# A change to a kernel

A Trainium2 kernel in raw Bass. Each change is traced through the code before it is run; then its result is given, and at the end why.

## The inputs

From the reference program:

~~~python
kernel_name = 'mk_metaformer_d1_conv_nchw384_r4_fc019b'
~~~

The reference program's inputs, by name, type and shape:

~~~text
x: float32 [1, 96, 48, 48]
L0_conv_w_qkv: float32 [288, 96]
L0_conv_b_qkv: float32 [288]
L0_conv_w_dw: float32 [288, 1, 3, 3]
L0_conv_b_dw: float32 [288]
L0_conv_w_proj: float32 [96, 96]
L0_conv_b_proj: float32 [96]
L0_conv_temperature: float32 [8, 1, 1]
L0_conv_a1: float32 [1]
L0_conv_a2: float32 [1]
L0_conv_a3: float32 [1]
L0_conv_a4: float32 [1]
L0_ffn_gate_w: float32 [96, 4]
L0_ffn_gate_b: float32 [4]
L0_ffn_w1: float32 [4, 96, 384]
L0_ffn_b1: float32 [4, 384]
L0_ffn_w2: float32 [4, 384, 96]
L0_ffn_b2: float32 [4, 96]
~~~

## The kernel

This version passes the check below. Parts that the changes do not touch are left out, as marked.

~~~python
import concourse.bass as bass
from concourse import mybir
from contextlib import ExitStack
F32 = mybir.dt.float32
F32R = mybir.dt.float32r
BF16 = mybir.dt.bfloat16
I32 = mybir.dt.int32
ALU = mybir.AluOpType
ACT = mybir.ActivationFunctionType
AX = mybir.AxisListType
C = 96
IMG = 48
TOK = IMG * IMG
POOL = IMG // 2
PIX = POOL * POOL
PAD = POOL + 2
HEADS = 8
DH = C // HEADS
KEEP = (DH // 2, DH * 2 // 3, DH * 3 // 4, DH * 4 // 5)
E = 4
HID = 4 * C
HT = HID // 128
NH = E * HT
CH = 384
NCH = TOK // CH
TPC = CH // 128
NT = TOK // 128
HALF = NCH // 2
NPAIR = NH // 2
LAG = 2
R_A, R_B, R_D = 1.19462228, 0.8408186804293909, 0.3181392240115599
R_UNIT = 8.297690914887248
R_SQ = 1.0 / R_UNIT ** 2
IDLE = {"start": 21, "softmax": 2}
BY_SCALAR = (1, 3, 5)
FIRST = 6
XT_PARTS = (0, 3, 9, 18)
XP = 5
XW = C + E
GO_PARTS = ((0, 0, 3), (2, 3, 9), (3, 9, 18))
BY_VECTOR_2 = (0, 1, 2, 3, 4, 5, 6, 7, 13, 14, 15, 16, 17)
BY_SCALAR_2 = (8, 9, 10, 11, 12)
SCALAR_TILES = {1: (8, 9), 2: (10, 11, 12)}
TURNS_IN_FIRST = ((), (), (), (1,), (2,), (3, 4))
WHOLE = {0: (0, 1, 2, 3, 4), 1: (), NCH - 1: (4, 5)}
EARLY_WHOLE = len(WHOLE[0]) + len(WHOLE[1])
TURN_ORDER = ((0, 0), (1, 0), (1, 1), (0, 1))
PREFILL = ((3,), (4,), (5, 6, 7, 8, 9, 10, 11, 12, 0, 1, 2, 13, 14, 15, 16, 17))
KEPT = 6
TURN_GATES_AT = 0
SECOND_CHUNK = {1: ((0, 0),), 2: ((0, 1),), 3: ((0, 2), (0, 3)), 4: ((1, 0),), 5: ((1, 1),)}
LAST_LOW_AT = 1
HB = 3
BANK = 512
TB = PIX // C
HP = PIX // 2
P_QKV = 0
P_PROJ = P_QKV + 3 * C
P_GATE = P_PROJ + C
P_DW = P_GATE + E
P_SPLIT = P_DW + 27
P_BDW = P_SPLIT
P_PW = P_BDW + 3
P_BPROJ = P_PW + C
P_TEMP = P_BPROJ + 1
P_A = P_TEMP + 1
P_B2 = P_A + 4
P_END = P_B2 + E
K_ID = 0
K_BLK = K_ID + 128
K_TRI = K_BLK + C
K_CEN = K_TRI + DH * DH
K_END = K_CEN + XW
PAIR_ORDER = ((1, 0), (0, 0), (2, 0), (1, 1), (0, 1), (1, 2), (0, 2), (2, 1), (2, 2))
QKV_ORDER = tuple((g, 2 * h + i) for g, h in PAIR_ORDER for i in range(2))
PAIR_BANK = {pair: (0, 2, 6)[i % 3] for i, pair in enumerate(PAIR_ORDER)}
TURNS_AHEAD = {(1, 0): (0, 1), (1, 2): (2, 3), (0, 3): (4,), (1, 4): (5,)}
K_POOLED = 1 + PAIR_ORDER.index((1, 2))
Q_POOLED = 1 + PAIR_ORDER.index((0, 2))
V_POOLED = len(PAIR_ORDER)
Q_TAPS = 3
KNORM_AT = 8
def finished(q):
    return tuple(e for e in range(E) if (HT * e + HT - 1) // 2 == q)
def gated_now(c, p):
    if is_chunk(c, 0):
        return ()
    if is_chunk(c, 1):
        return SECOND_CHUNK.get(p, ())
    if p < LAG:
        return tuple((c - 1, e) for e in finished(p - LAG + NPAIR))
    return tuple((c, e) for e in finished(p - LAG))
def is_kept(c, e):
    return isinstance(c, int) and c * E + e < KEPT
def is_whole(c, p):
    return isinstance(c, int) and p in WHOLE.get(c, ())
def pairs_until(c, p):
    return (divmod(n, NPAIR) for n in range(c * NPAIR + p + 1))
def splits(c, p):
    if isinstance(c, int):
        return sum(not is_whole(d, q) for d, q in pairs_until(c, p))
    return c * NPAIR + p + 1 - EARLY_WHOLE
def no_split_ahead(c, p):
    return isinstance(c, int) and splits(c, p) < 1
def is_chunk(c, n):
    return isinstance(c, int) and c == n
def build(nc, x, xt, par, b1, w1, w2, const, gbias, gates, out):
    ctx = ExitStack()
    with ctx:
        def sb(name, shape, dt=F32):
            return ctx.enter_context(nc.sbuf_tensor(name, shape, dt))
        def sem(name):
            return ctx.enter_context(nc.semaphore(name))
        psum = ctx.enter_context(nc.psum_tensor("psum", [128, 8 * BANK], F32))
        def bank(b, rows=C, cols=BANK, at=0):
            return psum[0:rows, b * BANK + at:b * BANK + at + cols]
        xs = sb("xs", [C, TOK])
        pars = sb("pars", [C + 1, P_END])
        cst = sb("cst", [128, K_END])
# ... lines 120 to 195 left out
        gop = sqj
        y0 = sb("y0", [C, KEPT * CH])
        yg = sb("yg", [C, E * CH])
        x_in = sem("x_in")
        xt_in = [sem(f"xt_in{i}") for i in range(3)]
# ... lines 201 to 231 left out
        l1_done, gelu_done, h_split, l2_done = sem("l1_done"), sem("gelu_done"), sem("h_split"), sem("l2_done")
        gates_out, gb_in = sem("gates_out"), [sem(f"gb_in{e}") for e in range(E)]
        gb0_in = [sem(f"gb0_in{i}") for i in range(2)]
        y_gated, acc_done = sem("y_gated"), sem("acc_done")
        y0_done = sem("y0_done")
        last_l2, last_gated, last_sum = sem("last_l2"), sem("last_gated"), sem("last_sum")
        gcompared = sem("gcompared")
        out_done = sem("out_done")
        block = ctx.enter_context(nc.Block())
        def padded(g):
            return pooled[:, g * PAD * PAD:(g + 1) * PAD * PAD].rearrange("p (a b) -> p a b", b=PAD)
        def tap(g, t, r0=0, rows=POOL):
            dy, dx = divmod(t, 3)
            return padded(g)[:, r0 + dy:r0 + dy + rows, dx:dx + POOL]
        def by_tile(t):
            return t[:, :].rearrange("p (t e) -> p t e", e=E)
        def per_expert(t):
            return t[:, :].unsqueeze(2).broadcast_to([128, NT, E])
        def grid(ap):
            return ap.rearrange("p (a b) -> p a b", b=POOL)
        def turn_bank(i, c):
            if i == 0:
                return 4 + c % 2
            return 5 - c % 2 if c else 2
        def x2_tile(k, n=C, at=0):
            b, t = (7, k) if k < TPC else (4 + (k - TPC) // XP, (k - TPC) % XP)
            return bank(b, 128, n, at=t * XW + at)
        def bank_tiles(b):
            return range(TPC) if b == 7 else range(TPC + (b - 4) * XP, TPC + (b - 3) * XP)
        def wait_normalised(engine, tiles):
            for order, which in ((BY_VECTOR_2, "by_vector"), (BY_SCALAR_2, "by_scalar")):
                last = max((order.index(k) + 1 for k in tiles if k in order), default=0)
                if last:
                    engine.wait_ge(ln[1][which], last)
        def tap_of(t, ap, b):
            dy, dx = divmod(t, 3)
            r = b * POOL // 2 + dy
            return ap[:, :].rearrange("p (a b) -> p a b", b=PAD)[:, r:r + POOL // 2, dx:dx + POOL]
        def x2_views(ap, c):
            px = CH // 4
            xv = cols(xs, c).rearrange("p (n f) -> p n f", f=4)
            return xv, cols(ap, c, px).unsqueeze(2).broadcast_to([C, px, 4])
        def xt_part(i):
            return slice(XT_PARTS[i] * C, XT_PARTS[i + 1] * C)
        def last_half(b):
            return slice(TOK - CH + b * CH // 2, TOK - CH + (b + 1) * CH // 2)
        def cols(ap, c, n=CH):
            return ap[:, bass.ds(c * n, n)]
        @block.sync
        def _(sp):
            for i in range(3):
                sp.dma_start(xT[:, xt_part(i)], xt[:, xt_part(i)]).then_inc(xt_in[i], 16)
            sp.wait_ge(xt_in[2], 16)
            sp.dma_start(w1s[0:C, :].rearrange("p (e h) -> p e h", e=E),
                         w1.rearrange("e d h -> d e h")).then_inc(w1_in, 16)
            sp.dma_start(w1s[C:C + 1, :], b1).then_inc(w1_in, 16)
            sp.dma_start(w2s[:, :].rearrange("p (j d) -> p j d", d=C),
                         w2.rearrange("e (t p) d -> p (e t) d", p=128)).then_inc(w2_in, 16)
            sp.dma_start(xs[:, :], x).then_inc(x_in, 16)
            sp.dma_start(gbs[:, :], gbias).then_inc(gbias_in, 16)
            sp.wait_ge(gT_copied, 1)
            sp.dma_start(gates.rearrange("e (t p) -> t e p", p=128), gateT[:, :]).then_inc(gates_out, 16)
            sp.wait_ge(gates_out, 16)
            for i in range(2):
                sp.dma_start(gb0[:, 2 * i * CH:2 * (i + 1) * CH].rearrange("p (e n) -> p e n", n=CH),
                             gates[2 * i:2 * i + 2, 0:CH].partition_broadcast(C)).then_inc(gb0_in[i], 16)
            for c in range(1, NCH + 1):
                if c < NCH:
                    for e in range(E):
                        if c > 1:
                            sp.wait_ge(y_gated, (c - 1) * E + e + 1)
                        sp.dma_start(cols(gb, e), gates[e, c * CH:(c + 1) * CH].partition_broadcast(C)).then_inc(gb_in[e], 16)
                if c < NCH:
                    sp.wait_ge(acc_done, c * E)
                    sp.dma_start(out[:, (c - 1) * CH:c * CH], cols(xs, c - 1)).then_inc(out_done, 16)
            for b in range(2):
                sp.wait_ge(last_sum, b + 1)
                sp.dma_start(out[:, last_half(b)], xs[:, last_half(b)]).then_inc(out_done, 16)
            sp.wait_ge(out_done, 16 * (NCH + 1))
        @block.gpsimd
        def _(pool):
            def low(dst, src, hi, done):
                return pool.tensor_tensor(dst, src, hi.bitcast(F32), ALU.subtract).then_inc(done, 1)
            pool.memset(pooled[:, :], 0.0).then_inc(ones_set, 1)
            pool.wait_ge(ones_set, 1)
            pool.memset(go[C:C + 1, :], 1.0).then_inc(go_set, 1)
            pool.wait_ge(go_set, 1)
            pool.wait_ge(par_in, 32)
            pool.wait_ge(dw_split, 1)
            low(dw_lo[:, :], pars[0:C, P_DW:P_DW + 27], dw_hi[:, :], dw_split)
            pool.wait_ge(dw_split, 2)
            pool.wait_ge(ident_in, 16)
            def low_diagonal(t):
                pool.tensor_scalar(diag_lo[:, t * C:(t + 1) * C], ident[0:C, 0:C],
                                   dw_lo[:, 9 + t:10 + t].bitcast(F32), None, ALU.mult).then_inc(diag_set, 1)
            for t in range(9):
                low_diagonal(t)
            for t in range(Q_TAPS, 9):
                pool.tensor_scalar(qd_lo[:, t * C:(t + 1) * C], ident[0:C, 0:C],
                                   dw_lo[:, t:t + 1].bitcast(F32), None, ALU.mult).then_inc(qd_set, 1)
            pool.wait_ge(ln[0]["by_vector"], NT - 3 * len(BY_SCALAR))
            pool.wait_ge(w_high, 1)
            low(w1_lo[:, :], w1s[:, :], w1_hi[:, :], w_split)
            pool.wait_ge(w_high, 2)
            low(w2_lo[:, :], w2s[:, :], w2_hi[:, :], w_split)
            pool.wait_ge(kp_split, 1)
            low(kp_lo[:, :], pooled[:, PAD * PAD:2 * PAD * PAD], kp_hi[:, :], kp_split)
            pool.wait_ge(qp_split, 1)
            low(qp_lo[:, :], pooled[:, 0:PAD * PAD], qp_hi[:, :], qp_split)
            pool.wait_ge(x_in, 16)
            pool.wait_ge(x2_prefilled, 1)
            pool.wait_ge(proj_ready, 2)
            pool.wait_ge(raw_taken, 2)
            for c in range(NCH):
                if c == HALF:
                    pool.wait_ge(gate_done, 1)
                xv, pv = x2_views(pr, c)
                pool.tensor_tensor(xv, xv, pv, ALU.add).then_inc(x2_ready, 1)
            pool.wait_ge(x2_ready, NCH)
            for c in range(NCH):
                for e in range(E if c < NCH - 1 else E - 1):
                    pool.wait_ge(y_gated, c * E + e + 1)
                    if e:
                        pool.wait_ge(acc_done, c * E + e)
                    pool.tensor_tensor(cols(xs, c), cols(xs, c), cols(yg, e), ALU.add).then_inc(acc_done, 1)
        @block.scalar
        def _(act):
            act.dma_start(pars[0:C, :], par[0:C, :]).then_inc(par_in, 16)
            act.dma_start(pars[C:C + 1, :], par[C:C + 1, :]).then_inc(par_in, 16)
            act.dma_start(cst[:, 0:K_BLK], const[:, 0:K_BLK]).then_inc(ident_in, 16)
            act.dma_start(cst[:, K_BLK:], const[:, K_BLK:]).then_inc(cst_in, 16)
            act.wait_ge(par_in, 32)
            act.activation(dw_hi[:, :], pars[0:C, P_DW:P_DW + 27], ACT.Copy).then_inc(dw_split, 1)
            act.wait_ge(go_set, 1)
            act.activation(xn_lo[C:C + 1, :], go[C:C + 1, :], ACT.Copy, scale=0.0).then_inc(lastrow_set, 1)
            act.wait_ge(ident_in, 16)
            for t in range(9):
                w = P_DW + 9 + t
                act.activation(diag_hi[:, t * C:(t + 1) * C], ident[0:C, 0:C], ACT.Copy,
                               scale=pars[0:C, w:w + 1]).then_inc(diag_set, 1)
            def normalise(c):
                act.wait_ge(ln[0]["rstd"], 1 if c * TPC < FIRST else 2)
                for k in range(c * TPC, (c + 1) * TPC):
                    act.activation(xnT[:, k * C:(k + 1) * C], xT[:, k * C:(k + 1) * C], ACT.Identity,
                                   scale=seed[:, k:k + 1], bias=nmr[:, k:k + 1]).then_inc(ln[0]["by_scalar"], 1)
            def normalise_x2(k):
                act.activation(xnT[:, k * C:(k + 1) * C], x2_tile(k), ACT.Copy,
                               scale=seed[:, k:k + 1]).then_inc(ln[1]["by_scalar"], 1)
            def copy_turned(c):
                act.wait_ge(ln[0]["turned"], c + 1)
                act.activation(cols(go, c)[0:C], bank(turn_bank(0, c), cols=CH), ACT.Copy).then_inc(xn_copied, 1)
            def take_high(c):
                act.wait_ge(ln[1]["turned"], c + 1)
                act.activation(cols(xn_hi, c)[0:C], bank(turn_bank(1, c), cols=CH), ACT.Copy).then_inc(ln[1]["hi"], 1)
# ... lines 386 to 419 left out
            for b in range(2):
                act.activation(khat[:, b * HP:(b + 1) * HP], qkc[:, PIX + b * HP:PIX + (b + 1) * HP], ACT.Copy,
                               scale=rnorm[:, 1:2]).then_inc(khat_ready, 1)
            for i, (g, b) in enumerate(TURN_ORDER):
                    act.wait_ge(qkT_done, i + 1)
                    act.activation(qkT[:, g * PIX + b * HP:g * PIX + (b + 1) * HP],
                                   bank(2 + 4 * g + b, cols=HP), ACT.Copy).then_inc(qkT_copied, 1)
            act.wait_ge(nmax_done, 1)
            act.activation(ex[:, :], sc[:, :], ACT.Exp, bias=nmax[:, 0:1]).then_inc(exp_done, 1)
            for n, (b, t0, t1) in enumerate(GO_PARTS):
                act.wait_ge(av_done, n + 1)
                px = (t1 - t0) * 32
# ... lines 432 to 437 left out
            def projection(b):
                act.wait_ge(proj_done, b + 1)
                act.activation(pr[:, b * HP:(b + 1) * HP], bank(1 + 2 * b, cols=HP), ACT.Identity,
                               bias=pars[0:C, P_BPROJ:P_BPROJ + 1]).then_inc(proj_ready, 1)
# ... lines 442 to 444 left out
            def gelu(c, p):
# ... lines 446 to 448 left out
                if is_whole(c, p):
                    if not (is_chunk(c, 0) and p < HB):
                        act.wait_ge(l2_done, 2 * (c * NPAIR + p - HB + 1))
                    act.activation(cols(h_whole, p % HB, 2 * CH).rearrange("p (j n) -> p j n", n=CH), src,
                                   ACT.Gelu).then_inc(gelu_done, 1)
                    return
                if not no_split_ahead(c, p - 2):
                    act.wait_ge(h_split, splits(c, p - 2))
                act.wait_ge(l2_done, 2 * (c * NPAIR + p - HB + 1))
# ... lines 458 to 460 left out
            def take_gates():
                act.wait_ge(gT_done, 1)
                act.activation(gateT[:, :], bank(4, NT * E, 128), ACT.Copy).then_inc(gT_copied, 1)
            def keep_outputs(c, q):
                for e in finished(q):
                    if c * E + e < KEPT:
                        act.wait_ge(l2_done, c * NH + (e + 1) * HT)
                        act.activation(cols(y0, c * E + e), bank(7 - e % 2, cols=CH), ACT.Identity,
                                       bias=pars[0:C, P_B2 + e:P_B2 + e + 1]).then_inc(y0_done, 1)
            def chunk(c):
                for p in range(NPAIR):
                    if is_chunk(c, 1) and p == TURN_GATES_AT:
                        take_gates()
                    gelu(c, p)
                    if is_chunk(c, 0):
                        if p == 1:
                            act.wait_ge(raw_taken, 2)
                        for k in SCALAR_TILES.get(p, ()):
                            normalise_x2(k)
                        for d in TURNS_IN_FIRST[p]:
                            take_high(d)
                        if p == 3:
                            act.wait_ge(gsub_done, 1)
                            act.activation(ge[:, :], gs[:, :], ACT.Tanh, scale=0.5).then_inc(gexp_done, 1)
                    if (is_chunk(c, 0) or is_chunk(c, 1)) and p >= LAG:
                        keep_outputs(c, p - LAG)
                    if is_chunk(c, 1):
                        if p == TURN_GATES_AT + 1:
                            take_high(5)
                        if p < LAG:
                            keep_outputs(0, p - LAG + NPAIR)
            chunk(0)
            chunk(1)
            with act.Fori(2, NCH - 1) as c:
                chunk(c)
            chunk(NCH - 1)
        @block.vector
        def _(dve):
            chain = [0]
            def link(ins, beside=None, step=0):
                chain[0] += 1
                ins.then_inc(dve_chain, 1)
                if beside:
                    beside(step)
                dve.wait_ge(dve_chain, chain[0])
            def rsqrt(y, v, nh, t, u, beside=None, out=None, factor=None):
                dve.tensor_scalar(nh, v, -0.5, None, ALU.mult)
                link(dve.tensor_scalar(y.bitcast(I32), v.bitcast(I32), -0.5, 1595932665.0, ALU.mult, ALU.add),
                     beside, 1)
                link(dve.tensor_tensor(t, y, y, ALU.mult), beside, 2)
                link(dve.tensor_tensor(t, t, nh, ALU.mult), beside, 3)
                dve.scalar_tensor_tensor(y, t, R_A, y, ALU.add, ALU.mult)
                link(dve.scalar_tensor_tensor(u, t, R_A, t, ALU.add, ALU.mult), beside, 4)
                if factor is not None:
                    dve.tensor_tensor(out, y, factor, ALU.mult)
                link(dve.scalar_tensor_tensor(t, t, R_A, u, ALU.add, ALU.mult), beside, 5)
                link(dve.scalar_tensor_tensor(u, t, R_B, t, ALU.add, ALU.mult), beside, 6)
                y = y if out is None else out
                return dve.scalar_tensor_tensor(y, u, R_D, y, ALU.add, ALU.mult)
            def low_from_bank(c):
                dve.wait_ge(ln[1]["hi"], c + 1)
                dve.tensor_tensor(cols(xn_lo, c)[0:C], bank(turn_bank(1, c), cols=CH),
                                  cols(xn_hi, c)[0:C].bitcast(F32), ALU.subtract).then_inc(ln[1]["lo"], 1)
            def split(c, p):
                n = c * NPAIR + p
                dve.wait_ge(gelu_done, n + 1)
                dve.wait_ge(l2_done, 2 * (n - HB + 1))
                h = cols(hf, p % 2, 2 * CH)
                hi, lo = cols(h_hi, p % HB, 2 * CH), cols(h_lo, p % HB, 2 * CH)
                dve.tensor_tensor(lo, h, hi.bitcast(F32), ALU.subtract).then_inc(h_split, 1)
            def second_norm():
                moments = mv[:, :].rearrange("p (t k) -> p t k", k=2)
                done = ln[1]["stats"]
                def statistics(k):
                    dve.wait_ge(x2T_done, k + 1 if k == TPC - 1 else (k + XP - TPC) // XP * XP + TPC)
                    dve.bn_stats(stats[:, k * 6:(k + 1) * 6], x2_tile(k)).then_inc(done, 1)
                def normalise(k):
                    dve.tensor_scalar(xnT[:, k * C:(k + 1) * C], x2_tile(k), seed[:, k:k + 1], None,
                                      ALU.mult).then_inc(ln[1]["by_vector"], 1)
                def scale(z, beside):
                    for k in range(z.start, z.stop):
                        dve.wait_ge(done, k + 1)
                        ins = dve.bn_aggr(mv[:, 2 * k:2 * k + 2], stats[:, k * 6:(k + 1) * 6])
                    link(ins, beside, 0)
                    link(dve.tensor_scalar(var[:, z], moments[:, z, 1], 1e-5, R_SQ, ALU.add, ALU.mult))
                    return rsqrt(seed[:, z], var[:, z], nhalf[:, z], newton[:, z], newton2[:, z], beside)
                def beside_first(step):
                    if step >= 2:
                        statistics(TPC + step - 2)
# ... lines 550 to 571 left out
            def first_norm():
                moments = mv[:, :].rearrange("p (t k) -> p t k", k=2)
                done = ln[0]["stats"]
                def statistics(k):
                    if k in XT_PARTS:
                        dve.wait_ge(xt_in[XT_PARTS.index(k)], 16)
                    dve.bn_stats(stats[:, k * 6:(k + 1) * 6], xT[:, k * C:(k + 1) * C]).then_inc(done, 1)
                def normalise(k):
                    dve.tensor_scalar(xnT[:, k * C:(k + 1) * C], xT[:, k * C:(k + 1) * C], mv[:, 2 * k:2 * k + 1],
                                      seed[:, k:k + 1], ALU.subtract, ALU.mult).then_inc(ln[0]["by_vector"], 1)
                def scale(z, beside):
                    for k in range(z.start, z.stop):
                        dve.wait_ge(done, k + 1)
                        ins = dve.bn_aggr(mv[:, 2 * k:2 * k + 2], stats[:, k * 6:(k + 1) * 6])
                    link(ins, beside, 0)
                    link(dve.tensor_scalar(var[:, z], moments[:, z, 1], 1e-6, R_SQ, ALU.add, ALU.mult))
                    link(rsqrt(seed[:, z], var[:, z], nhalf[:, z], newton[:, z], newton2[:, z], beside))
                    dve.scalar_tensor_tensor(nmr[:, z], moments[:, z, 0], -1.0, seed[:, z], ALU.mult,
                                             ALU.mult).then_inc(ln[0]["rstd"], 1)
                def beside_first(step):
                    statistics(FIRST + step)
# ... lines 593 to 600 left out
                for c in (2, 4):
                    for k in range(c * TPC, (c + 1) * TPC):
                        normalise(k)
                    if c == 2:
                        pool(1, 0)
            def pool(g, h):
                dve.wait_ge(qkv_done, 1 + QKV_ORDER.index((g, 2 * h + 1)))
                b = PAIR_BANK[g, h]
                src = psum[0:C, b * BANK:(b + 2) * BANK].rearrange("p (c n) -> p c n", n=BANK)[:, :, 0:CH].rearrange(
                    "p c (a b f) -> p c a b f", b=POOL, f=4)
                dst = padded(g)[:, 1 + 8 * h:9 + 8 * h, 1:1 + POOL].rearrange("p (c a) b -> p c a b", c=2)
                dve.tensor_reduce(dst, src, AX.X, ALU.max).then_inc(pool_done, 1)
            dve.memset(idle_b[:, :].bitcast(F32), 0.0).then_inc(idle_set, 1)
            dve.memset(xn_hi[C:C + 1, :].bitcast(F32), 1.0).then_inc(lastrow_set, 1)
            dve.wait_ge(ones_set, 1)
            first_norm()
            for g, h in PAIR_ORDER[1:]:
                pool(g, h)
            dve.wait_ge(pool_done, V_POOLED)
            def whole_tap(g, t, first, o, done):
                w = pars[0:C, P_DW + 9 * g + t:P_DW + 9 * g + t + 1]
                if first:
                    return dve.tensor_scalar(grid(o), tap(g, t), w, pars[0:C, P_BDW + g:P_BDW + g + 1], ALU.mult,
                                             ALU.add)
                dve.wait_ge(done, t)
                return dve.scalar_tensor_tensor(grid(o), tap(g, t), w, grid(o), ALU.mult, ALU.add)
            def v_tap(t):
                whole_tap(2, t, t == 0, vc[:, :], vtap_done).then_inc(vtap_done if t < 8 else v_ready, 1)
            for t in range(KNORM_AT):
                if t < Q_TAPS:
                    whole_tap(0, t, t == 0, qpart[:, :], qtap_done).then_inc(qtap_done, 1)
                v_tap(t)
            def v_beside(step):
                if KNORM_AT + step < 9:
                    v_tap(KNORM_AT + step)
            dve.wait_ge(ssq_done, 2)
            link(dve.tensor_scalar(n2[:, 1:2], ssq[:, 1:2], ssq[:, 3:4], 1e-24 * R_SQ, ALU.add, ALU.max), v_beside, 0)
            rsqrt(rnorm[:, 1:2], n2[:, 1:2], n2h[:, 1:2], n2t[:, 1:2], n2u[:, 1:2], v_beside).then_inc(knorm_done, 1)
            dve.wait_ge(qtap_done, Q_TAPS)
            for b in range(2):
                dve.wait_ge(qmm_done, b + 1)
                q = qkc[:, b * HP:(b + 1) * HP]
                dve.tensor_tensor(q, bank(b, cols=HP), qpart[:, b * HP:(b + 1) * HP],
                                  ALU.add).then_inc(qconv_done, 1)
                dve.wait_ge(qconv_done, b + 1)
                ins = dve.scalar_tensor_tensor(sqj[:, b * HP:(b + 1) * HP], q, R_SQ, q, ALU.mult, ALU.mult,
                                               accum_out=ssq[:, 2 * b:2 * b + 1])
            link(ins)
            link(dve.tensor_scalar(n2[:, 0:1], ssq[:, 0:1], ssq[:, 2:3], 1e-24 * R_SQ, ALU.add, ALU.max))
            link(rsqrt(rnorm[:, 0:1], n2[:, 0:1], n2h[:, 0:1], n2t[:, 0:1], n2u[:, 0:1], out=rqt[:, :],
                       factor=pars[0:C, P_TEMP:P_TEMP + 1]))
            dve.wait_ge(score_done, 1)
            link(dve.scalar_tensor_tensor(sc_blk[:, :], bank(1, cols=C), rqt[:, 0:1], cst[0:C, K_BLK:K_BLK + C],
                                          ALU.mult, ALU.mult))
            link(dve.tensor_reduce(sc[:, :], sc_blk[:, :].rearrange("p (h d) -> p d h", d=DH), AX.X, ALU.add))
            dve.tensor_reduce(nmax[:, :], sc[:, :], AX.X, ALU.max, negate=True).then_inc(nmax_done, 1)
            other = sc[:, :].unsqueeze(1).broadcast_to([C, DH, DH])
            own = sc[:, :].unsqueeze(2).broadcast_to([C, DH, DH])
            sq3 = lambda t: t[:, :].rearrange("p (i j) -> p i j", j=DH)
            link(dve.tensor_tensor(sq3(ahead), other, own, ALU.subtract))
            link(dve.tensor_tensor(above[:, :], ahead[:, :], cst[0:C, K_TRI:K_TRI + DH * DH], ALU.is_gt))
            link(dve.tensor_reduce(rank[:, :], sq3(above), AX.X, ALU.add))
            dve.wait_ge(exp_done, 1)
            for i, k in enumerate(KEEP):
                ins = dve.scalar_tensor_tensor(kept[:, i * DH:(i + 1) * DH], rank[:, :], float(k), ex[:, :],
                                               ALU.is_lt, ALU.mult, accum_out=ksum[:, i:i + 1])
# ... lines 667 to 670 left out
            link(dve.tensor_tensor(by_k(scaled), by_k(kept), coef[:, :].unsqueeze(2).broadcast_to([C, 4, DH]),
                                   ALU.mult))
            link(dve.tensor_reduce(att[:, :], scaled[:, :].rearrange("p (k d) -> p d k", d=DH), AX.X, ALU.add))
            dve.tensor_tensor(att_blk[:, :].rearrange("p (h d) -> p h d", d=DH),
                              att[:, :].unsqueeze(1).broadcast_to([C, HEADS, DH]),
# ... lines 676 to 679 left out
            def scores_less_maximum():
                dve.wait_ge(gbias_in, 16)
                dve.wait_ge(raw_taken, 2)
                link(dve.tensor_tensor(by_tile(gs), by_tile(gs), gbs[:, :].unsqueeze(1).broadcast_to([128, NT, E]),
                                       ALU.add))
                link(dve.tensor_reduce(gm[:, :], by_tile(gs), AX.X, ALU.max))
                dve.tensor_tensor(by_tile(gs), by_tile(gs), per_expert(gm), ALU.subtract).then_inc(gsub_done, 1)
            def compare_experts():
                dve.wait_ge(gsub_done, 1)
                g4 = gcmp[:, :].rearrange("p (t i j) -> p t i j", i=E, j=E)
                other = by_tile(gs).unsqueeze(2).broadcast_to([128, NT, E, E])
                own = by_tile(gs).unsqueeze(3).broadcast_to([128, NT, E, E])
                link(dve.tensor_tensor(g4, other, own, ALU.is_gt))
                for i in range(1, E):
                    dve.tensor_tensor(g4[:, :, i, 0:i], other[:, :, i, 0:i], own[:, :, i, 0:i],
                                      ALU.is_ge).then_inc(gcompared, 1)
                dve.wait_ge(gcompared, E - 1)
                dve.tensor_reduce(grank[:, :], g4, AX.X, ALU.add).then_inc(gcompared, 1)
            def weigh_experts():
                dve.wait_ge(gcompared, E)
                dve.wait_ge(gexp_done, 1)
                dve.tensor_scalar(gs[:, :], ge[:, :], -1.0, 1.0, ALU.mult, ALU.add)
                link(dve.tensor_scalar(ge[:, :], ge[:, :], 1.0, None, ALU.add))
                link(dve.reciprocal(gs[:, :], gs[:, :]))
                link(dve.tensor_tensor(ge[:, :], ge[:, :], gs[:, :], ALU.mult))
                dve.tensor_reduce(gm[:, :], by_tile(ge), AX.X, ALU.add)
                link(dve.scalar_tensor_tensor(gate[:, :], grank[:, :], 2.0, ge[:, :], ALU.is_lt, ALU.mult))
                link(dve.tensor_reduce(gsum[:, :], by_tile(gate), AX.X, ALU.add))
                link(dve.scalar_tensor_tensor(gm[:, :], gm[:, :], 1e-9, gsum[:, :], ALU.mult, ALU.add))
                link(dve.reciprocal(gsum[:, :], gm[:, :]))
                dve.tensor_tensor(by_tile(gate), by_tile(gate), per_expert(gsum), ALU.mult).then_inc(gate_done, 1)
            def output(c, e):
                if is_chunk(c, 0):
                    dve.wait_ge(gb0_in[e // 2], 16)
                else:
                    dve.wait_ge(gb_in[e], 16 * c)
                if not is_chunk(c, 0):
                    dve.wait_ge(acc_done, (c - 1) * E + e + 1)
                if is_kept(c, e):
                    dve.wait_ge(y0_done, c * E + e + 1)
                    dve.tensor_tensor(cols(yg, e), cols(y0, c * E + e), cols(gb0 if c == 0 else gb, e),
                                      ALU.mult).then_inc(y_gated, 1)
                else:
                    dve.wait_ge(l2_done, c * NH + (e + 1) * HT)
                    dve.scalar_tensor_tensor(cols(yg, e), bank(7 - e % 2, cols=CH),
                                             pars[0:C, P_B2 + e:P_B2 + e + 1], cols(gb, e),
                                             ALU.add, ALU.mult).then_inc(y_gated, 1)
            def chunk(c):
                for p in range(NPAIR):
                    if not is_whole(c, p):
                        split(c, p)
                    if is_chunk(c, 1) and p == LAST_LOW_AT:
                        low_from_bank(5)
                    for d, e in gated_now(c, p):
                        output(d, e)
            second_norm()
            scores_less_maximum()
            low_from_bank(1)
            compare_experts()
            low_from_bank(2)
            weigh_experts()
            low_from_bank(3)
            low_from_bank(4)
            split(0, NPAIR - 1)
            chunk(1)
            with dve.Fori(2, NCH - 1) as c:
                chunk(c)
            chunk(NCH - 1)
            output(NCH - 1, E - 2)
            dve.wait_ge(gb_in[E - 1], 16 * (NCH - 1))
            dve.wait_ge(acc_done, (NCH - 1) * E)
            for b in range(2):
                y = cols(yg, E - 1)[:, b * CH // 2:(b + 1) * CH // 2]
                dve.wait_ge(last_l2, b + 1)
                dve.scalar_tensor_tensor(y, bank(6 - 2 * b, cols=CH // 2), pars[0:C, P_B2 + E - 1:P_B2 + E],
                                         cols(gb, E - 1)[:, b * CH // 2:(b + 1) * CH // 2],
                                         ALU.add, ALU.mult).then_inc(last_gated, 1)
                if b == 0:
                    dve.wait_ge(acc_done, NCH * E - 1)
                dve.wait_ge(last_gated, b + 1)
                dve.tensor_tensor(xs[:, last_half(b)], xs[:, last_half(b)], y, ALU.add).then_inc(last_sum, 1)
        @block.tensor
        def _(pe):
            def idle(n, b):
                for _ in range(n):
                    pe.matmul(bank(b, 128), idle_b[:, 0:128], idle_b[:, :], start=True, stop=True)
            def turn_back(i, c):
                if i == 0:
                    if c >= 2:
                        pe.wait_ge(xn_copied, c - 1)
                else:
                    wait_normalised(pe, range(c * TPC, (c + 1) * TPC))
                    if c in (1, 2):
                        wait_normalised(pe, bank_tiles(turn_bank(1, c)))
                    elif c >= 3:
                        pe.wait_ge(ln[1]["lo"], c - 1)
                    if c == NCH - 1:
                        pe.wait_ge(gT_copied, 1)
                which = "by_scalar" if c in BY_SCALAR else "by_vector"
                ahead = sum((d in BY_SCALAR) == (c in BY_SCALAR) for d in range(c)) * TPC
                for t in range(TPC):
                    k = c * TPC + t
                    if i == 0:
                        pe.wait_ge(ln[0][which], ahead + t + 1)
                    ins = pe.transpose(bank(turn_bank(i, c), cols=128, at=t * 128), xnT[:, k * C:(k + 1) * C], ident)
                ins.then_inc(ln[i]["turned"], 1)
            def three(o, w_hi, w_lo, m_hi, m_lo, start=True, stop=True):
                pe.matmul(o, w_hi, m_hi, start=start, stop=False)
                pe.matmul(o, w_lo, m_hi, start=False, stop=False)
                return pe.matmul(o, w_hi, m_lo, start=False, stop=stop)
# ... lines 790 to 796 left out
            pe.wait_ge(go_set, 1)
            for i, (g, c) in enumerate(QKV_ORDER):
                for d in TURNS_AHEAD.get((g, c), ()):
                    turn_back(0, d)
                pe.wait_ge(xn_copied, c + 1)
# ... lines 802 to 805 left out
                elif i == 5:
                    pe.wait_ge(wx_set, 2)
                if i % 2 == 0 and i >= 6:
                    pe.wait_ge(pool_done, i // 2 - 2)
                w = slice(P_QKV + g * C, P_QKV + (g + 1) * C)
                pe.matmul(bank(PAIR_BANK[g, c // 2] + c % 2, cols=CH), pars[:, w], cols(go, c),
                          start=True, stop=True).then_inc(qkv_done, 1)
            def conv(at, taps, w_hi, w_lo, p_hi, p_lo, split, done):
                for b in range(2):
                    for t in taps:
                        d = slice(t * C, (t + 1) * C)
                        pe.matmul(bank(at + b, cols=HP), w_hi[:, d], tap_of(t, p_hi, b), start=(t == taps[0]),
                                  stop=False)
                        pe.matmul(bank(at + b, cols=HP), w_lo[:, d], tap_of(t, p_hi, b), start=False, stop=False)
                    pe.wait_ge(split, 2)
                    for t in taps:
                        ins = pe.matmul(bank(at + b, cols=HP), w_hi[:, t * C:(t + 1) * C], tap_of(t, p_lo, b),
                                        start=False, stop=(t == 8))
                    ins.then_inc(done, 1)
            pe.wait_ge(xn_copied, NCH)
            pe.wait_ge(diag_set, 18)
            pe.wait_ge(kp_split, 1)
# ... lines 828 to 832 left out
            def turn(g, b):
                for t in range(TB // 2):
                    at = b * HP + t * C
                    src = khat[:, at:at + C] if g else qkc[:, at:at + C]
                    ins = pe.transpose(bank(2 + 4 * g + b, cols=C, at=t * C), src, ident[0:C, 0:C])
                ins.then_inc(qkT_done, 1)
            def prefill(tiles):
                for k in tiles:
                    ins = pe.matmul(x2_tile(k, XW), xs[:, k * 128:(k + 1) * 128], cst[0:C, K_CEN:K_END],
                                    start=k in (0, TPC, TPC + XP, TPC + 2 * XP), stop=False, skip_group_check=True)
                return ins
# ... lines 844 to 846 left out
            def scores(b):
                for j in range(b * TB // 2, (b + 1) * TB // 2):
                    ins = pe.matmul(bank(1, cols=C), qkT[:, j * C:(j + 1) * C],
                                    qkT[:, PIX + j * C:PIX + (j + 1) * C], start=(j == 0), stop=(j == TB - 1))
                return ins
            for g, b in TURN_ORDER[:3]:
                pe.wait_ge(khat_ready if g else qconv_done, b + 1)
                turn(g, b)
            prefill(PREFILL[0])
# ... lines 856 to 871 left out
            pe.wait_ge(go_set, 1)
            for n, (b, t0, t1) in enumerate(GO_PARTS):
                pe.wait_ge(gelu_o, n + 1)
                for k in range(t0, t1):
                    pe.matmul(x2_tile(k, XW), go[:, k * 128:(k + 1) * 128], wx[:, :], start=False, stop=True,
                              skip_group_check=True).then_inc(x2T_done, 1)
            def projection(b):
                pe.matmul(bank(1 + 2 * b, cols=HP), pars[0:C, P_PROJ:P_PROJ + C], gop[:, b * HP:(b + 1) * HP],
                          start=True, stop=True).then_inc(proj_done, 1)
# ... lines 881 to 884 left out
            def turn_gates():
                pe.wait_ge(gate_done, 1)
                pe.wait_ge(ln[1]["lo"], 4)
                pe.transpose(bank(4, NT * E, 128), gate[:, :], ident).then_inc(gT_done, 1)
# ... lines 889 to 891 left out
            def opening_products():
                for high in (True, False):
                    if not high:
                        pe.wait_ge(ln[1]["lo"], 1)
                    for j in range(2):
                        w = slice(j * 128, (j + 1) * 128)
                        o = bank(j, 128, CH)
                        if high:
                            if j == 1:
                                pe.wait_ge(proj_ready, 1)
                            pe.matmul(o, w1_hi[:, w], cols(xn_hi, 0), start=True, stop=False)
                            pe.matmul(o, w1_lo[:, w], cols(xn_hi, 0), start=False, stop=False)
                        else:
                            ins = pe.matmul(o, w1_hi[:, w], cols(xn_lo, 0), start=False, stop=True)
                ins.then_inc(l1_done, 1)
            def first_product(c, p):
                for j in (2 * p, 2 * p + 1):
                    if is_chunk(c, 1) and j == 2 * TURN_GATES_AT + 1:
                        turn_gates()
                    w = slice(j * 128, (j + 1) * 128)
                    ins = three(bank(2 * (p % 2) + j % 2, 128, CH), w1_hi[:, w], w1_lo[:, w], cols(xn_hi, c),
                                cols(xn_lo, c))
                ins.then_inc(l1_done, 1)
            def output_bank_free(c, e):
                if is_chunk(c, 0) and e < 2:
                    wait_normalised(pe, bank_tiles(7 - e))
                    pe.wait_ge(raw_taken, 1)
                    return
                if is_kept(c, e - 2):
                    pe.wait_ge(y0_done, c * E + e - 1)
                else:
                    pe.wait_ge(y_gated, c * E + e - 1)
            def second_product(c, q):
                if is_whole(c, q):
                    pe.wait_ge(gelu_done, c * NPAIR + q + 1)
                else:
                    pe.wait_ge(h_split, splits(c, q))
                for j in (2 * q, 2 * q + 1):
                    e, t = divmod(j, HT)
                    if t == 0:
                        output_bank_free(c, e)
                    o = bank(7 - e % 2, cols=CH)
                    w = slice(j * C, (j + 1) * C)
                    at = (q % HB) * 2 * CH + (j % 2) * CH
                    if is_whole(c, q):
                        ins = pe.matmul(o, w2s[:, w], h_whole[:, at:at + CH], start=(t == 0), stop=(t == HT - 1))
                    else:
                        ins = three(o, w2_hi[:, w], w2_lo[:, w], h_hi[:, at:at + CH], h_lo[:, at:at + CH],
                                    start=(t == 0), stop=(t == HT - 1))
                    ins.then_inc(l2_done, 1)
            def chunk(c):
                for p in range(NPAIR):
                    if not (is_chunk(c, 0) and p < 2):
                        pe.wait_ge(gelu_done, c * NPAIR + p - 1)
                    if p == 0 and isinstance(c, int) and c:
                        pe.wait_ge(ln[1]["hi"], c + 1)
                        pe.wait_ge(ln[1]["lo"], c + 1)
                    if is_chunk(c, 0) and p == 1:
                        pe.wait_ge(proj_ready, 2)
                    if is_chunk(c, 0) and p == 0:
                        opening_products()
                    else:
                        first_product(c, p)
                    if is_chunk(c, 0):
                        for d in TURNS_IN_FIRST[p]:
                            turn_back(1, d)
                    if is_chunk(c, 1) and p == TURN_GATES_AT + 1:
                        turn_back(1, 5)
                    if p >= LAG:
                        second_product(c, p - LAG)
                    elif not is_chunk(c, 0):
                        second_product(c - 1, p - LAG + NPAIR)
            chunk(0)
            chunk(1)
            pe.wait_ge(ln[1]["lo"], NCH)
            with pe.Fori(2, NCH - 1) as c:
                chunk(c)
            chunk(NCH - 1)
            def last_product(j, b, at):
                return pe.matmul(bank(6 - 2 * b, cols=CH // 2), w2s[:, j * C:(j + 1) * C],
                                 h_whole[:, at + b * CH // 2:at + (b + 1) * CH // 2],
                                 start=(j == NH - HT), stop=(j == NH - 1))
            q = NPAIR - LAG
            at = (q % HB) * 2 * CH
            pe.wait_ge(gelu_done, NCH * NPAIR - 1)
            j = 2 * q
            pe.matmul(bank(7, cols=CH), w2s[:, j * C:(j + 1) * C], h_whole[:, at:at + CH],
                      start=False, stop=True).then_inc(l2_done, 1)
            output_bank_free(NCH - 1, E - 1)
            for b in range(2):
                last_product(j + 1, b, at + CH)
            at = ((q + 1) % HB) * 2 * CH
            pe.wait_ge(gelu_done, NCH * NPAIR)
            for b in range(2):
                last_product(j + 2, b, at)
                last_product(j + 3, b, at + CH).then_inc(last_l2, 1)
def _constants():
    import numpy as np
    k = np.zeros((128, K_END), np.float32)
    k[:, K_ID:K_ID + 128] = np.eye(128)
    k[:C, K_BLK:K_BLK + C] = np.kron(np.eye(HEADS), np.ones((DH, DH)))
    k[:C, K_CEN:K_CEN + C] = np.eye(C) - 1.0 / C
    k[:, K_TRI:K_TRI + DH * DH] = -np.finfo(np.float32).tiny * np.tril(np.ones((DH, DH)), -1).reshape(-1)
    return k
def kernel(x, L0_conv_w_qkv, L0_conv_b_qkv, L0_conv_w_dw, L0_conv_b_dw, L0_conv_w_proj, L0_conv_b_proj,
           L0_conv_temperature, L0_conv_a1, L0_conv_a2, L0_conv_a3, L0_conv_a4,
           L0_ffn_gate_w, L0_ffn_gate_b, L0_ffn_w1, L0_ffn_b1, L0_ffn_w2, L0_ffn_b2):
    import numpy as np
    import concourse.bacc as bacc
    from concourse import mybir as mb
    from concourse.bass_utils import run_bass_kernel_spmd as run
    f = lambda a: np.ascontiguousarray(np.asarray(a))
    xp = f(f(x).reshape(C, POOL, 2, POOL, 2).transpose(0, 1, 3, 2, 4)).reshape(C, TOK)
# ... lines 1005 to 1013 left out
    par[:C, P_TEMP] = np.repeat(f(L0_conv_temperature).reshape(-1), DH)
    for i, a in enumerate((L0_conv_a1, L0_conv_a2, L0_conv_a3, L0_conv_a4)):
        par[:C, P_A + i] = f(a)[0]
    par[:C, P_B2:P_B2 + E] = f(L0_ffn_b2).T
    arrays = {
# ... lines 1019 to 1025 left out
        "gbias": np.tile(f(L0_ffn_gate_b).reshape(1, E), (128, 1)),
    }
    nc = bacc.Bacc("TRN2", target_bir_lowering=False, num_devices=1)
    args = [nc.dram_tensor(n, a.shape, mb.dt.float32, kind="ExternalInput").ap() for n, a in arrays.items()]
    gates = nc.dram_tensor("gates", (E, TOK), mb.dt.float32, kind="Internal").ap()
    out = nc.dram_tensor("out", (C, TOK), mb.dt.float32, kind="ExternalOutput").ap()
# ... lines 1032 to 1036 left out
~~~

## The check

Each version is built for the chip and then run in the instruction-level simulator with its race detector on. The run must end, and the outputs must be finite and agree with the reference within bounds. A version can fail by a data race, a semaphore race, a deadlock, NaN or inf, wrong values, a read of memory that it has not written, or a refusal by the build. The simulator fills memory that was never written with NaN and refuses most reads of bytes that still belong to an earlier tile.

## Change 1, to the kernel above

~~~diff
--- before.py
+++ after.py
@@ -46,9 +46,13 @@
 EARLY_WHOLE = len(WHOLE[0]) + len(WHOLE[1])
 TURN_ORDER = ((0, 0), (1, 0), (1, 1), (0, 1))
 PREFILL = ((3,), (4,), (5, 6, 7, 8, 9, 10, 11, 12, 0, 1, 2, 13, 14, 15, 16, 17))
-KEPT = 6
+KEPT = E
 TURN_GATES_AT = 0
-SECOND_CHUNK = {1: ((0, 0),), 2: ((0, 1),), 3: ((0, 2), (0, 3)), 4: ((1, 0),), 5: ((1, 1),)}
+GATED_EARLY = {(1, 2): ((0, 0),), (1, 3): ((1, 0),), (1, 4): ((1, 1),), (1, 5): ((0, 1),),
+               (2, 0): ((1, 2),), (2, 1): ((1, 3),), (2, 2): ((0, 2),), (2, 3): ((2, 0),), (2, 4): ((2, 1),),
+               (2, 5): ((0, 3),)}
+FIRST_GATED = tuple(o for at in sorted(GATED_EARLY) for o in GATED_EARLY[at]) + ((2, 2), (2, 3))
+SENT_AT = {3: (1,), 4: (0, 2), 5: (3,), 6: (4,)}
 LAST_LOW_AT = 1
 HB = 3
 BANK = 512
@@ -83,13 +87,19 @@
 def finished(q):
     return tuple(e for e in range(E) if (HT * e + HT - 1) // 2 == q)
 def gated_now(c, p):
-    if is_chunk(c, 0):
-        return ()
-    if is_chunk(c, 1):
-        return SECOND_CHUNK.get(p, ())
+    if isinstance(c, int) and c < 3:
+        return GATED_EARLY.get((c, p), ())
     if p < LAG:
         return tuple((c - 1, e) for e in finished(p - LAG + NPAIR))
     return tuple((c, e) for e in finished(p - LAG))
+def gated_until(c, e):
+    if isinstance(c, int) and c < 3:
+        return FIRST_GATED.index((c, e)) + 1
+    return c * E + e + 1
+def slot_before(c, e):
+    if isinstance(c, int) and c < 3:
+        return max((n + 1 for n, o in enumerate(FIRST_GATED[:FIRST_GATED.index((c, e))]) if o[1] == e), default=0)
+    return (c - 1) * E + e + 1
 def is_kept(c, e):
     return isinstance(c, int) and c * E + e < KEPT
 def is_whole(c, p):
@@ -299,11 +309,11 @@
                 if c < NCH:
                     for e in range(E):
                         if c > 1:
-                            sp.wait_ge(y_gated, (c - 1) * E + e + 1)
+                            sp.wait_ge(y_gated, gated_until(c - 1, e))
                         sp.dma_start(cols(gb, e), gates[e, c * CH:(c + 1) * CH].partition_broadcast(C)).then_inc(gb_in[e], 16)
-                if c < NCH:
-                    sp.wait_ge(acc_done, c * E)
-                    sp.dma_start(out[:, (c - 1) * CH:c * CH], cols(xs, c - 1)).then_inc(out_done, 16)
+                for d in SENT_AT.get(c, ()):
+                    sp.wait_ge(acc_done, gated_until(d, E - 1))
+                    sp.dma_start(out[:, d * CH:(d + 1) * CH], cols(xs, d)).then_inc(out_done, 16)
             for b in range(2):
                 sp.wait_ge(last_sum, b + 1)
                 sp.dma_start(out[:, last_half(b)], xs[:, last_half(b)]).then_inc(out_done, 16)
@@ -348,12 +358,12 @@
                 xv, pv = x2_views(pr, c)
                 pool.tensor_tensor(xv, xv, pv, ALU.add).then_inc(x2_ready, 1)
             pool.wait_ge(x2_ready, NCH)
-            for c in range(NCH):
-                for e in range(E if c < NCH - 1 else E - 1):
-                    pool.wait_ge(y_gated, c * E + e + 1)
-                    if e:
-                        pool.wait_ge(acc_done, c * E + e)
-                    pool.tensor_tensor(cols(xs, c), cols(xs, c), cols(yg, e), ALU.add).then_inc(acc_done, 1)
+            order = FIRST_GATED + tuple((c, e) for c in range(3, NCH) for e in range(E))
+            for n, (c, e) in enumerate(order[:-1]):
+                pool.wait_ge(y_gated, n + 1)
+                if n:
+                    pool.wait_ge(acc_done, n)
+                pool.tensor_tensor(cols(xs, c), cols(xs, c), cols(yg, e), ALU.add).then_inc(acc_done, 1)
         @block.scalar
         def _(act):
             act.dma_start(pars[0:C, :], par[0:C, :]).then_inc(par_in, 16)
@@ -713,8 +723,8 @@
                     dve.wait_ge(gb0_in[e // 2], 16)
                 else:
                     dve.wait_ge(gb_in[e], 16 * c)
-                if not is_chunk(c, 0):
-                    dve.wait_ge(acc_done, (c - 1) * E + e + 1)
+                if not isinstance(c, int) or slot_before(c, e):
+                    dve.wait_ge(acc_done, slot_before(c, e))
                 if is_kept(c, e):
                     dve.wait_ge(y0_done, c * E + e + 1)
                     dve.tensor_tensor(cols(yg, e), cols(y0, c * E + e), cols(gb0 if c == 0 else gb, e),
@@ -742,7 +752,8 @@
             low_from_bank(4)
             split(0, NPAIR - 1)
             chunk(1)
-            with dve.Fori(2, NCH - 1) as c:
+            chunk(2)
+            with dve.Fori(3, NCH - 1) as c:
                 chunk(c)
             chunk(NCH - 1)
             output(NCH - 1, E - 2)
@@ -917,10 +928,11 @@
                     wait_normalised(pe, bank_tiles(7 - e))
                     pe.wait_ge(raw_taken, 1)
                     return
-                if is_kept(c, e - 2):
-                    pe.wait_ge(y0_done, c * E + e - 1)
+                d, f = (c, e - 2) if e >= 2 else (c - 1, e + 2)
+                if is_kept(d, f):
+                    pe.wait_ge(y0_done, d * E + f + 1)
                 else:
-                    pe.wait_ge(y_gated, c * E + e - 1)
+                    pe.wait_ge(y_gated, gated_until(d, f))
             def second_product(c, q):
                 if is_whole(c, q):
                     pe.wait_ge(gelu_done, c * NPAIR + q + 1)
@@ -964,7 +976,8 @@
             chunk(0)
             chunk(1)
             pe.wait_ge(ln[1]["lo"], NCH)
-            with pe.Fori(2, NCH - 1) as c:
+            chunk(2)
+            with pe.Fori(3, NCH - 1) as c:
                 chunk(c)
             chunk(NCH - 1)
             def last_product(j, b, at):
~~~

### Trace

1. The diff, hunk by hunk.
 - Constants: `KEPT` goes 6 to 4. `SECOND_CHUNK` becomes `GATED_EARLY`, with `FIRST_GATED` and `SENT_AT` new.
 - Helpers: `gated_now` uses the table for Python-int c below 3. `gated_until` and `slot_before` are new.
 - sync: counts of `y_gated` before the `gb` reloads, and the time and `acc_done` count of each `out` DMA from `xs`.
 - gpsimd: the accumulation order over `xs` and `yg`.
 - vector: the `acc_done` wait before a write of `cols(yg, e)`; chunk 2 is unrolled and the loop starts at 3.
 - tensor: the wait that frees bank 7 or 6 (`y0_done` or `y_gated`); chunk 2 is unrolled and the loop starts at 3.

2. The order of gating. `sorted(GATED_EARLY)` plus the tail gives positions 1 to 12: (0,0), (1,0), (1,1), (0,1), (1,2), (1,3), (0,2), (2,0), (2,1), (0,3), (2,2), (2,3). `finished` gives e0 at q=1, e1 at 2, e2 at 4, e3 at 5. The vector queue emits the first ten in chunks 1 and 2. Loop trip c=3 emits (c-1,2) at p=0 and (c-1,3) at p=1, which are (2,2) and (2,3). It then emits (3,0) at p=3 and (3,1) at p=4. The `y_gated` increments therefore match gpsimd's `order`, whose 24 entries less one give 23 additions, the count that the tail awaits as `NCH * E - 1`.

3. Does each `gb` reload wait for its last reader? Chunk 2 loads wait for 2, 3, 5, 6, exactly the positions of (1,0) to (1,3). Chunk 3 loads wait for 8, 9, 11, 12, matching (2,0) to (2,3). Chunk 4 waits for 13 to 16. Chunk 0 reads only `gb0`, since all four of its outputs are kept. Each reload also follows a reader that waited for the previous `gb_in[e]` count, so 16*c cannot be filled by a later DMA.

4. The stores. At c=3, chunk 1 waits for `acc_done` 6; its additions are 2, 3, 5, 6. At c=4, chunk 0 waits for 10 and chunk 2 for 12. At c=5, chunk 3 waits for 16; at c=6, chunk 4 waits for 20. Five stores and two halves make 7 times 16, equal to the final wait of 16*(NCH+1). Nothing adds to those columns afterwards.

5. Bank release on the tensor engine.
 - (1,0) and (1,1) wait for `y0_done` 3 and 4, covering (0,2) and (0,3).
 - (1,2) waits for `y_gated` 2 and (1,3) for 3. (2,0), (2,1) wait for 5, 6; (2,2) waits for 8.
 - (2,3) starts at j=9 in q=4, thus inside loop trip c=3 at p=0, with c-1 a register expression. It waits for 2*4+1+1 = 10; (2,1) is position 9, so this is one more than needed.
 Could that 10 block? Position 10 is (0,3), emitted by the vector queue at (2,5), after `split(2,5)`. That split needs `gelu_done` 18 and `l2_done` 30, both supplied by tensor work in chunk 2. No cycle arises. Trip c=3 then waits for 11 before (3,0) and 12 before (3,1), both exact.

6. Kept outputs. Scalar evacuates (0,0) to (0,3), `y0_done` reaches 4, and `y0` holds 4*CH columns; the largest index read is 3. (1,0) and (1,1) now come straight from banks 7 and 6 after `l2_done` 15 and 18. Tensor reuse of those banks waits for their `y_gated` in step 5, so no bank is rewritten under the vector read.

7. Slots of `yg` with int c. `slot_before` gives (1,0) 1, (0,1) 3, (0,2) 5, (2,0) 2, (2,1) 4, (0,3) 6; (0,0), (1,1), (1,2), (1,3) need nothing. Each equals the addition that last read the slot. Each awaited addition depends only on earlier vector outputs, so there is no cycle.

8. Slots of `yg` inside the loop, trip c=3. The call is `output(c - 1, e)` with a register expression, so the test `isinstance(c, int) and c < 3` is false and `return (c - 1) * E + e + 1` applies, with its c equal to 2.
 - e=2: 1*4+2+1 = 7. The previous user of slot 2 is (0,2), position 7. Exact.
 - e=3: 1*4+3+1 = 8. The previous user of slot 3 is (0,3), position 10.
 The table lookup would have given 10. So (2,3) overwrites `cols(yg, 3)` knowing only that additions 1 to 8 are done, while gpsimd's tenth, `pool.tensor_tensor(cols(xs, c), cols(xs, c), cols(yg, e), ALU.add)` for (0,3), reads those bytes.

9. Does another wait order the tenth addition before that write? The vector queue at c=3, p=0 and p=1 waits for `gelu_done`, `l2_done`, `gb_in[2]`, `gb_in[3]` at 32, and `acc_done` 7 then 8. `gelu_done` comes from scalar and `l2_done` from tensor; tensor waits for `y_gated`, never `acc_done`. The `gb_in[3]` increment for chunk 2 follows `y_gated` 6 on sync, before sync's first `acc_done` wait (6, at c=3). The vector's earlier waits on `acc_done` reach at most 7. Engines are independent processors synchronised only through semaphores, as the Trainium skill's architecture overview states, so the write and the read are unordered. In time the addition normally finishes about two steps earlier, so values would probably be right, but the ordering is absent.

10. Later slots. (3,0) waits for 9 (needs 8), (3,1) for 10 (needs 9), (3,2) for 11 and (3,3) for 12, exact. Trip c=4 waits for 13 to 16 and so on, all regular. The final `acc_done` wait of 20 covers (4,3).

11. Left-out lines: the storage of `gb0`, whose life now runs to (2,5), cannot be checked for sharing; the tail of `second_norm` and the start of `gelu` are unchanged and do not wait on accumulations in any printed line.

12. Weighing. Tables, stores, reloads and banks close. What remains is the `yg` slot 3 overwrite by (2,3), ordered only to addition 8 where 10 is required. It occurs in the first loop trip on every schedule as a missing ordering, and the forecast is that the race detector reports it between vector's write and gpsimd's read.

Verdict before the run: it fails with a data race (chance of passing: 6 in 100).

### Result

The version failed with a data race.

~~~text
RaceCondition: Single-core race (core 0)
WRITE(yg) without proper synchronization with prior op READ(yg) which is Pool instruction #43, but this WRITE is only synchronized with Pool instructions through #41.
Prior Instruction I-192 :  PL TensorTensor wait:S[acc_done]>=9 out=[dt.float32@xs_set:[[2304, 96], [1, 384]]] in=[dt.float32@xs_set:[[2304, 96], [1, 384]], dt.float32@yg_set+1152:[[1536, 96], [1, 384]]] op=AluOpType.add  update:S[acc_done]++1
Current Instruction I-1027 : DVE TensorScalarPtr wait:S[l2_done]>=R[DVE_tmp_1024] out=[dt.float32@yg_set+1152:[[1536, 96], [1, 384]]] in=[dt.float32@psum_set+3072:[[4096, 96], [1, 384]], dt.float32@pars_set+523:[[524, 96], [1, 1]], dt.float32@gb_set+1152:[[1536, 96], [1, 384]]] op0=AluOpType.add reverse0=False op1=AluOpType.mult reverse1=False apply_transpose=False is_tensor_scalar_addr=False is_scalar_tensor_tensor=True is_tensor_tensor_scan=False negate_second_output=False  update:S[y_gated]++1
~~~

## Trying a fix

Step 8 found it: I-1027 is (2,3) rewriting yg at offset 1152, and I-192, which waits for acc_done 9, is the tenth addition. Pool #41 is the eighth, #43 the tenth. The register branch of slot_before must return at least 10 there; other trips must stay covered.

~~~diff
--- before.py
+++ after.py
@@ -100,5 +100,5 @@
     if isinstance(c, int) and c < 3:
         return max((n + 1 for n, o in enumerate(FIRST_GATED[:FIRST_GATED.index((c, e))]) if o[1] == e), default=0)
-    return (c - 1) * E + e + 1
+    return c * E + e - 1
 def is_kept(c, e):
     return isinstance(c, int) and c * E + e < KEPT
~~~

The first trip now waits for 9 and 10, covering needs of 7 and 10. Every later output that takes its count from the formula waits two additions beyond its former count, and two positions before its own, so each awaited addition depends only on outputs already issued and no cycle forms. The remaining risk is a second fault hidden behind this one, such as the storage of gb0 in left-out lines; the printed waits otherwise close. Chance of passing: 88 in 100.

The patched version passed the check.

The pass confirms that (2,3) is ordered after the reader of its slot; the patched version was not run on a chip. The patch cures the fault but adds more order than needed: (2,2) waits for 9 where 7 would do, and (3,0) and (3,1) wait three additions beyond the last readers of their slots, and every later output that takes its count from the formula waits two. Unrolling chunk 3 on vector would let the table supply 7 and 10; that was not run.

## Why change 1 failed

A write into a reused slot must be ordered after the slot's last read. The rule comes from the message and from the Trainium skill's architecture overview: engines run in parallel and only semaphores order them. Before the change gpsimd added in chunk order, so `(c - 1) * E + e + 1` was exact for every slot. A chip lacks the ordering too; damage depends on Pool lagging (not run).

The trace in hindsight. The forecast was right. Step 8 decided it, and step 9 ruled out an indirect ordering; the message confirms both the pair and the gap. One false detail is in step 10: "Trip c=4 waits for 13 to 16". That trip emits (3,2), (3,3), (4,0), (4,1), so its `acc_done` waits in the failing version are 11, 12, 13, 14; the values 13 to 16 belong to chunk 4's outputs. Step 5 is also inexact in "both supplied by tensor work in chunk 2": scalar increments `gelu_done`, after tensor's products. Neither changes the verdict. Step 11 rightly left the storage of `gb0` open; the patched version still reads `gb0` at (2, 5) and meets no fault there in the simulator.

To carry over. When outputs sharing a buffer slot are reordered by a table, check the first iterations of the loop that still computes its wait by formula: its count must reach the table position of the last reader of that slot, unless another wait already orders the write after that read.
